# A change to a kernel

A Trainium2 kernel in raw Bass. Each change is traced through the code before it is run; then its result is given, and at the end why.

## The inputs

From the reference program:

~~~python
kernel_name = 'mk_cond_seq_d4_seqx_r8_7ae296'
~~~

The reference program's inputs, by name, type and shape:

~~~text
x: float32 [32, 128, 144]
cond_1152: float32 [32, 144]
L0_cond_g1: float32 [1]
L0_cond_g2: float32 [1]
L0_cond_qkv_w: float32 [432, 144]
L0_cond_qkv_b: float32 [432]
L0_cond_qg: float32 [1]
L0_cond_kg: float32 [1]
L0_cond_proj_w: float32 [144, 144]
L0_cond_proj_b: float32 [144]
L0_cond_fc1_w: float32 [576, 144]
L0_cond_fc1_b: float32 [576]
L0_cond_fc2_w: float32 [144, 576]
L0_cond_fc2_b: float32 [144]
L0_cond_ada_w: float32 [864, 144]
L0_cond_ada_b: float32 [864]
L1_cond_w_qkv: float32 [144, 432]
L1_cond_b_qkv: float32 [432]
L1_cond_w_proj: float32 [144, 144]
L1_cond_b_proj: float32 [144]
L1_cond_w_fc1: float32 [144, 576]
L1_cond_b_fc1: float32 [576]
L1_cond_w_fc2: float32 [576, 144]
L1_cond_b_fc2: float32 [144]
L1_cond_w_ada: float32 [144, 864]
L1_cond_b_ada: float32 [864]
L2_cond_qkv_w: float32 [144, 432]
L2_cond_qkv_b: float32 [432]
L2_cond_out_w: float32 [144, 144]
L2_cond_out_b: float32 [144]
L2_cond_w1: float32 [144, 576]
L2_cond_b1: float32 [576]
L2_cond_w2: float32 [576, 144]
L2_cond_b2: float32 [144]
L2_cond_ada_w: float32 [144, 864]
L2_cond_ada_b: float32 [864]
L3_cond_qkv_w: float32 [144, 432]
L3_cond_qkv_b: float32 [432]
L3_cond_proj_w: float32 [144, 144]
L3_cond_proj_b: float32 [144]
L3_cond_fc1_w: float32 [144, 576]
L3_cond_fc1_b: float32 [576]
L3_cond_fc2_w: float32 [576, 144]
L3_cond_fc2_b: float32 [144]
L3_cond_ada_w: float32 [144, 864]
L3_cond_ada_b: float32 [864]
~~~

## The kernel

This version passes the check below. Parts that the changes do not touch are left out, as marked.

~~~python
from contextlib import ExitStack
import concourse.bass as bass
from concourse import mybir
F32 = mybir.dt.float32
BF16 = mybir.dt.bfloat16
ALU = mybir.AluOpType
ACT = mybir.ActivationFunctionType
AX_X = mybir.AxisListType.X
LAYERS = 4
FLOW = "aaat"
KINDS = "a" * LAYERS
SEQS, TOK, DIM = 32, 128, 144
HEADS = 16
HD = DIM // HEADS
HIDDEN = 4 * DIM
REM = DIM - 128
COPIES = 7
REM_ROWS = COPIES * REM
MID_ROW, LOW_ROW, BIAS_ROW = 64, 96, 48
GB = 4
GT = GB * TOK
H1_BUFS = 3
GROUPS = SEQS // GB
NG = LAYERS * GROUPS
QKM = 96
QKT = 2 * DIM // QKM
FCT = 5
FCM = [128, 128, 128, 128, 64]
Q_PARTS = (0, 0, 0, 1, 1, 2)
K_PARTS = (1, 0, 2, 0, 1, 0)
PARTS = len(Q_PARTS) * HD
HALF = 64
MASK_ROW = PARTS
MAX_ROW = HALF - 2
MASKED = -1e20
BLOCKS, SAME = 16, TOK // 16
STACK_LOADS = 4
PIECES = 8
LAST_STORE = 4 * 3 - 1
O_ROW = 96
CH = 4
CHUNKS = HEADS // CH
STEPS = GB * CHUNKS
CHUNK_ORDER = (0, 2, 1, 3)
PBUFS = 4
def layer_of(g):
    return g // GROUPS
def flow_of(g):
    return FLOW[layer_of(g)]
def place_of(i):
    b, k = divmod(i, CHUNKS)
    return b, CHUNK_ORDER[k]
def first_seq(g):
    return (g % GROUPS) * GB
def ok(g):
    return 0 <= g < NG
def flow_is(g, flow):
    return ok(g) and flow_of(g) == flow
def normed_heads(g):
    return ok(g) and layer_of(g) == 0
USES = {
# ... lines 62 to 72 left out
}
for _i in range(STEPS):
    USES[f"S{_i}"] = ("score", _i % 2, "max_done", _i)
for _T in range(QKT):
    USES[f"Q{_T}"] = ("score", 0, "qk_taken", _T)
    USES[f"X{_T}"] = ("score", (0, 1, 1)[_T], "qk_scaled", _T)
BANK = {name: use[:2] for name, use in USES.items()}
def uses_of(g):
    J, L, M, P, Q = g + 1, g + 2, g + 3, g - 1, g - 2
    scores = {pair: [(f"S{2 * pair}", of), (f"S{2 * pair + 1}", of)] for pair, of in
              ((0, J), (1, J), (2, J), (3, J), (4, J), (5, g), (6, g), (7, g))}
    t, late = flow_is(J, "t"), normed_heads(L)
    order = [("T2_0", Q), ("OD2", P), ("Q1", L), ("T2_1", Q)]
    order += scores[5] + ([("V1", g)] if flow_is(g, "a") else []) + ([("V0", J)] if t else [])
    order += [("Q2", L), ("OD3", P), ("mT2", g)] + ([("V1", J)] if t else [])
    order += [("F0", Q), ("F1", Q)] + scores[6] + [("F2", Q), ("F3", Q)] + scores[7] + [("F4", Q)]
# ... lines 89 to 94 left out
BODIES = range(-3, NG + 3)
USE_BEFORE = {}
# ... lines 97 to 101 left out
W_COLS = 3 * DIM + HIDDEN
ONES = 8
CONSTS = 4 + 1 + QKM // HEADS + 2 + 1 + 1
MASKS = 6 + 2 + 3
PER_GROUP = {
    "exp_table": 1, "gelu_table": 1,
    "n1_stats": GB, "n1_aggr": GB, "n1_var": 3, "n1_rstd": 1, "n1_ready": GB + 1,
    "n2_stats": GB, "n2_aggr": GB, "n2_var": 3, "n2_rstd": 1, "n2_ready": GB + 1,
    "h1_parts": 4, "h2_parts": 4,
    "t1_done": 2, "t2_done": 2,
    "h1_ready": 8, "h2_ready": 8,
    "qk_done": QKT, "qk_taken": QKT, "qk_high": QKT, "qk_mid": QKT, "qk_low": QKT,
    "v_done": 2, "v_ready": 2,
    "score_done": STEPS, "max_done": STEPS, "max_high": GB, "max_low": GB,
    "mT_done": GB, "mT_copied": GB,
    "st_done": STEPS, "exp_done": STEPS, "pv_done": STEPS,
    "o_copied": GB, "o_tok_done": GB, "o_recip": GB, "o_normed": GB, "o_flip_done": GB, "oT_ready": GB,
    "proj_done": 2, "proj_gated": 2, "x_attn": 2,
    "fc1_done": FCT, "gelu_ready": FCT, "fc2_done": 2, "mlp_gated": 2, "x_mlp": 2,
    "mods1": 2, "mods2": 2,
    "v_mixed": 4, "ordered_q": PIECES // 2, "ordered_q_late": PIECES // 2, "ordered_k": PIECES,
    "qk_rest": QKT, "qk_sq": QKT, "norm_done": 1, "norm_max": 1, "norm_ln": 1, "norm_exp": 1, "norm_y2": 1, "norm_t": 1,
    "norm_y": 1, "spread_done": QKT, "qk_scaled": QKT,
}
PER_GROUP_DMA = {"parts_stored": 4 * 3, "stack_loaded": STACK_LOADS, "m_loaded0": 2, "m_loaded1": 2, "m_loaded2": 2,
                 "m_loaded3": 2, "gates0_loaded": 1, "gates1_loaded": 1,
                 "v_stored": GB, "v_loaded": 1}
TOKEN_ONLY = {"v_mixed", "ordered_q", "ordered_q_late", "ordered_k", "v_stored", "v_loaded"}
FIRST_TOKEN_GROUP = FLOW.index("t") * GROUPS
GELU = [ACT.Gelu_apprx_tanh, ACT.Gelu_apprx_tanh, ACT.Gelu_apprx_tanh, ACT.Gelu]
def blocks_kernel(nc, t, out):
    ctx = ExitStack()
    with ctx:
        def sb(name, shape, dt=F32):
            return ctx.enter_context(nc.sbuf_tensor(name, shape, dt))
        def ps(name):
            return ctx.enter_context(nc.psum_tensor(name, [128, 512], F32))
        x = sb("x", [128, SEQS, DIM])
        w_h = [sb(f"w_h{l}", [128, W_COLS]) for l in range(LAYERS)]
        w_h_rem = [sb(f"w_h_rem{l}", [128, W_COLS], BF16) for l in range(LAYERS)]
        w_o = [sb(f"w_o{l}", [128, DIM]) for l in range(LAYERS)]
        w_o_rem = [sb(f"w_o_rem{l}", [128, DIM]) for l in range(LAYERS)]
        w_f2 = [sb(f"w_f2{l}", [128, FCT, DIM]) for l in range(LAYERS)]
        mod_main = sb("mod_main", [128, LAYERS, 4, SEQS])
        mod_rem = sb("mod_rem", [REM_ROWS, LAYERS, 4, SEQS])
# ... lines 147 to 169 left out
        HALF_STACK = HEADS * GT // 2 // 2
# ... lines 171 to 234 left out
        stack_dram = [nc.dram_tensor(f"stack_dram{i}", [2, HALF, HEADS, GT], BF16, kind="Internal").ap() for i in range(2)]
        gates_dram = nc.dram_tensor("gates_dram", [LAYERS, 2, SEQS, DIM], F32, kind="Internal").ap()
        v_dram = nc.dram_tensor("v_dram", [2, HEADS, GT // 2, HD], F32, kind="Internal").ap()
        S = {name: ctx.enter_context(nc.semaphore(name)) for name in [*PER_GROUP, *PER_GROUP_DMA]}
        setup = {name: ctx.enter_context(nc.semaphore("set_" + name)) for name in (
# ... lines 240 to 242 left out
        def need(eng, name, g, k):
            unit, n = (1, PER_GROUP[name]) if name in PER_GROUP else (16, PER_GROUP_DMA[name])
            if name in TOKEN_ONLY:
                g = g - FIRST_TOKEN_GROUP
            value = unit * (n * g + k + 1)
            if value > 0 and g < NG:
                eng.wait_ge(S[name], value)
        def bank_of(use):
            at, i = BANK[use]
            return banks[at][i]
        def rows_of(g, b):
            return x[:, first_seq(g) + b, :]
        def pair_of(g, h):
            at = first_seq(g) + 2 * h
            return x[:, at:at + 2, :].rearrange("p b n -> p (b n)")
        def columns_of(tile, flow, b):
            if flow == "a":
                return tile[:, b * TOK:(b + 1) * TOK].rearrange("p (t f e) -> p t f e", f=2, e=BLOCKS // 2)
            return tile[:, :].rearrange("p (f t b e) -> p b t f e", f=2, t=SAME, b=GB)[:, b]
        def by_halves(tile):
            return tile.rearrange("p (t f e) -> p t f e", f=2, e=BLOCKS // 2)
        def score_columns(s, g, c, b, j, rows):
            at = c // 2 * HALF
            room = stack[g % 2][s][at:at + rows, :]
            e = (CH * c + j) % (HEADS // 2)
            if flow_of(g) == "a":
                return room.rearrange("p (h n) -> p h n", h=HEADS // 2)[:, e, b * TOK:(b + 1) * TOK]
            return room.rearrange("p (e n) -> p e n", n=TOK)[:, b * (BLOCKS // 2) + e, :]
        def piece_of(g, s, k):
            n = 2 * BLOCKS // PIECES
            return (stack[g % 2][s].rearrange("p (c m) -> p c m", m=TOK)[:, k * n:(k + 1) * n, :],
                    stage[s].rearrange("p (m c) -> p c m", m=TOK)[:, k * n:(k + 1) * n, :])
        @block.sync
        def _(eng):
# ... lines 277 to 295 left out
            def load_gates(g, w):
                if not ok(g):
                    return
                need(eng, ("proj_gated", "mlp_gated")[w], g - 1, 1)
                at = first_seq(g)
                src = gates_dram[layer_of(g), w, at:at + GB].rearrange("b n -> (b n)")
                eng.dma_start(gates[:, w, :, :].rearrange("p b n -> p (b n)"), src.partition_broadcast(128))\
                   .then_inc(S[f"gates{w}_loaded"], 16)
            def store_parts(L):
                if not ok(L):
                    return
                for i, (part, ready) in enumerate(((part_high, "qk_high"), (part_mid, "qk_mid"),
                                                   (part_low, "qk_low"))):
                    need(eng, ready, L, QKT - 1)
                    if i == 0:
                        need(eng, "stack_loaded", L - 2, STACK_LOADS - 1)
                    for s, T, p0, p1 in ((0, 0, 0, QKM), (0, 1, 0, DIM - QKM), (1, 1, DIM - QKM, QKM), (1, 2, 0, QKM)):
                        copies = (Q_PARTS, K_PARTS)[s]
# ... lines 314 to 324 left out
                            eng.dma_start(dst, src).then_inc(S["parts_stored"], 16)
            def load_stack(L):
                if not ok(L):
                    return
                need(eng, "parts_stored", L, LAST_STORE)
                if flow_of(L) == "a":
                    if L == 1:
                        eng.wait_ge(setup["split"], 7 * LAYERS)
                    need(eng, "st_done", L - 2, STEPS - 1)
                    for s in range(2):
                        for f in range(2):
                            eng.dma_start(stack[L % 2][s][f * HALF:(f + 1) * HALF, :],
                                          stack_dram[L % 2][s, :, f * HEADS // 2:(f + 1) * HEADS // 2, :]
                                          .rearrange("r h n -> r (h n)")).then_inc(S["stack_loaded"], 16)
                    return
                need(eng, "ordered_q", L - 1, PIECES // 2 - 1)
                need(eng, "ordered_q_late", L - 1, PIECES // 2 - 1)
                need(eng, "ordered_k", L - 1, PIECES - 1)
                for s in range(2):
                    for f in range(2):
                        eng.dma_start(stage[s][f * HALF:(f + 1) * HALF, :].rearrange("r (h n) -> r h n", h=HEADS),
                                      stack_dram[L % 2][s, :, :, f * GT // 2:(f + 1) * GT // 2])\
                           .then_inc(S["stack_loaded"], 16)
            def mask_on(L):
                need(eng, "stack_loaded", L - 2, STACK_LOADS - 1)
                eng.dma_start(stack_dram[L % 2][0, MASK_ROW:MASK_ROW + SAME], mask_q[:, :]
                              .rearrange("p (o n) -> p o n", o=1).broadcast_to([SAME, HEADS, GT]))\
                   .then_inc(setup["mask_on"], 16)
                eng.wait_ge(setup["mask_on"], 16 * (L - FIRST_TOKEN_GROUP + 1))
            def store_values(J):
                if not flow_is(J, "t"):
                    return
                for i in range(GB):
                    need(eng, "v_ready", J, i // 2)
                    if i == 0:
                        need(eng, "v_loaded", J - 1, 0)
                    n = i % 2 * TOK
                    eng.dma_start(v_dram[i // 2, :, n:n + TOK, :].rearrange("h t d -> t h d"),
                                  v_tok[:, i, :].rearrange("p (h d) -> p h d", d=HD)).then_inc(S["v_stored"], 16)
            def load_values(J):
                if not flow_is(J, "t"):
                    return
                need(eng, "v_stored", J, GB - 1)
                need(eng, "v_mixed", J - 1, 3)
                eng.dma_start(v_mix[:, :, :].rearrange("p (f b) n -> p f (b n)", f=2),
                              v_dram.rearrange("f h t d -> f (h t d)").rearrange("f (r c) -> r f c", r=128))\
                   .then_inc(S["v_loaded"], 16)
            def load_max(g, b):
                if not flow_is(g, "a"):
                    return
                need(eng, "mT_copied", g, b)
                if b == 0:
                    need(eng, "stack_loaded", g, STACK_LOADS - 1)
                for f in range(2):
                    at = f * HALF
                    row = f * HALF + MAX_ROW
                    eng.dma_start(stack[g % 2][0][row:row + 2, :].rearrange("r (h n) -> r h n", n=GT)
                                  [:, :, b * TOK:(b + 1) * TOK], max_T[at:at + HEADS, b, :]).then_inc(S[f"m_loaded{b}"], 16)
            def store_out(g):
                if not ok(g) or layer_of(g) < LAYERS - 1:
                    return
                need(eng, "x_mlp", g, 1)
                at = first_seq(g)
                eng.dma_start(out[at:at + GB].rearrange("b t d -> t b d"), x[:, at:at + GB, :])\
                   .then_inc(setup["out"], 16)
            eng.wait_ge(setup["pads"], 64)
            eng.wait_ge(setup["mods_done"], LAYERS)
            def body(g):
                J, L = g + 1, g + 2
                if L in (FIRST_TOKEN_GROUP, FIRST_TOKEN_GROUP + 1):
                    mask_on(L)
                load_max(g, 2)
                store_values(J)
                if not normed_heads(L):
                    store_parts(L)
                load_max(g, 3)
                store_out(g - 3)
                load_gates(g, 0)
                load_values(J)
                load_max(J, 0)
                load_gates(g - 1, 1)
                if normed_heads(L) and not normed_heads(g + 3):
                    store_parts(L)
                load_max(J, 1)
                if normed_heads(L) and normed_heads(g + 3):
                    store_parts(L)
                load_stack(L)
# ... lines 412 to 415 left out
        def _(eng):
# ... lines 417 to 458 left out
            def mods_of(g, i):
                if not ok(g):
                    return
                need(eng, ("h1_ready", "h2_ready")[i], g - 1, 7)
                at = first_seq(g)
                name = ("mods1", "mods2")[i]
                eng.tensor_copy(mods[i][:, :, :], mod_main[:, layer_of(g), 2 * i:2 * i + 2, at:at + GB])\
                   .then_inc(S[name], 1)
                eng.tensor_copy(mods_rem[i][:, :, :], mod_rem[:, layer_of(g), 2 * i:2 * i + 2, at:at + GB])\
                   .then_inc(S[name], 1)
            def rstd_of(g, i):
                if not ok(g):
                    return
                need(eng, ("n1_var", "n2_var")[i], g, 2)
                need(eng, ("n1_ready", "n2_ready")[i], g - 1, GB - 1)
                eng.tensor_tensor(rstd[i][:, :], var[i][:, :], neg_half[:, :], ALU.pow)\
                   .then_inc(S[("n1_rstd", "n2_rstd")[i]], 1)
            def add_mlp(g, h):
                if not ok(g):
                    return
                need(eng, "mlp_gated", g, h)
                eng.tensor_tensor(pair_of(g, h), pair_of(g, h), gated[1][:, h, :], ALU.add).then_inc(S["x_mlp"], 1)
            def low(L, T):
                if not ok(L):
                    return
                need(eng, "qk_mid", L, T)
                if T == 0:
                    need(eng, "parts_stored", L - 1, LAST_STORE)
                eng.tensor_tensor(part_low[:, T, :], qk_rest[:, T, :], part_mid[:, T, :], ALU.subtract)\
                   .then_inc(S["qk_low"], 1)
            def order_keys(g, b):
                if not flow_is(g, "t"):
                    return
                need(eng, "stack_loaded", g, STACK_LOADS - 1)
                if b == 0:
                    need(eng, "st_done", g - 2, STEPS - 1)
                for k in (2 * b, 2 * b + 1):
                    eng.tensor_copy(*piece_of(g, 1, k)).then_inc(S["ordered_k"], 1)
            eng.wait_ge(setup["mods_kept"], 2 * LAYERS + 1)
            def body(g):
                J, L, M, P, Q = g + 1, g + 2, g + 3, g - 1, g - 2
                if not normed_heads(L):
                    low(L, 1)
                    low(L, 2)
                mods_of(P, 1)
                mods_of(M, 0)
                order_keys(J, 0)
                rstd_of(M, 0)
                order_keys(J, 1)
                add_mlp(Q, 0)
                rstd_of(P, 1)
                order_keys(J, 2)
                order_keys(J, 3)
                add_mlp(Q, 1)
                if normed_heads(L):
                    for T in range(QKT):
                        low(L, T)
                if not normed_heads(M):
                    low(M, 0)
            for g in BODIES:
                body(g)
        @block.scalar
        def _(eng):
            eng.wait_ge(setup["c"], 32)
            eng.activation(c_exp[:, 0, :], cT[:, :], ACT.Exp, scale=-1.0).then_inc(setup["c_exp"], 1)
            eng.activation(c_exp_rem[:, 0, :], cT_rem[0:REM, :], ACT.Exp, scale=-1.0)\
               .then_inc(setup["c_exp"], 1)
            for h in range(4):
                n = SEQS // 4
                eng.dma_start(x[:, h * n:(h + 1) * n, :], t["x"][h * n:(h + 1) * n].rearrange("b t d -> t b d"))\
# ... lines 529 to 544 left out
            for l in range(LAYERS):
                eng.wait_ge(setup["mods_done"], l + 1)
                eng.activation(gate_rows[:, l, :], mod_banks[l][1][0:SEQS, 0:2 * DIM], ACT.Copy if l else ACT.Tanh)\
                   .then_inc(setup["gates_kept"], 1)
            def first_use(name, g, func):
                need(eng, name, g - 1, 0)
                k = ("exp_table", "gelu_table").index(name)
                eng.activation(table_use[:, 1 + k:2 + k], table_use[:, 0:1], func).then_inc(S[name], 1)
            def modulated(g, i, h):
# ... lines 554 to 570 left out
                for b in (2 * h, 2 * h + 1):
                    c = (b % 2) * 256
                    eng.activation(columns_of((h1T[g % H1_BUFS], h2T)[i], flow, b), by_halves(bank[:, c:c + TOK]), ACT.Identity,
                                   bias=mods[i][:, 0, b:b + 1], scale=mods[i][:, 1, b:b + 1])\
                       .then_inc(S[("h1_ready", "h2_ready")[i]], 1)
            def exponentials(g, pair):
                if not ok(g):
                    return
                for i in (2 * pair, 2 * pair + 1):
                    need(eng, "st_done", g, i)
                    if i >= PBUFS:
                        need(eng, "pv_done", g, i - PBUFS)
                    else:
                        need(eng, "pv_done", g - 1, i - PBUFS + STEPS)
                    eng.activation(probs[:, i % PBUFS, :], st_bank[i % 2][:, :], ACT.Exp, scale=float(HD) ** -0.5)\
                       .then_inc(S["exp_done"], 1)
            def square(L, T):
                need(eng, "qk_taken", L, T)
                if T == 0:
                    need(eng, "qk_low", L - 1, QKT - 1)
                eng.activation(qk_sq[:, T, :], qk_raw[:, T, :], ACT.Square).then_inc(S["qk_sq"], 1)
            def norm_log(L):
                need(eng, "norm_max", L, 0)
                eng.activation(norm_t[:, 0, :], norm2, ACT.Ln).then_inc(S["norm_ln"], 1)
            def norm_root(L):
                need(eng, "norm_ln", L, 0)
                eng.activation(norm_y[:, 0, :], norm_t[:, 0, :], ACT.Exp, scale=-0.5)\
                   .then_inc(S["norm_exp"], 1)
            def high(L, T):
                if not ok(L):
                    return
                if T == 0:
                    need(eng, "parts_stored", L - 1, LAST_STORE)
                if normed_heads(L):
                    need(eng, "qk_scaled", L, T)
                    src = qk_raw[:, T, :]
                else:
                    need(eng, "qk_done", L, T)
                    src = bank_of(f"Q{T}")[0:QKM, :]
                eng.activation(part_high[:, T, :], src, ACT.Copy).then_inc(S["qk_high"], 1)
            def values(J, h):
                need(eng, "v_done", J, h)
                bank = bank_of(f"V{h}")[:, 0:2 * DIM]
                if flow_of(J) == "t":
                    need(eng, "v_stored", J - 1, GB - 1)
                    eng.activation(v_tok[:, 2 * h:2 * h + 2, :].rearrange("p b n -> p (b n)"), bank, ACT.Copy)\
                       .then_inc(S["v_ready"], 1)
                    return
                need(eng, "pv_done", J - 1, 8 * h + 7)
                eng.activation(v_aug[:, 2 * h:2 * h + 2, :, 0:HD],
                               bank.rearrange("p (b h d) -> p b h d", b=2, d=HD), ACT.Copy)\
                   .then_inc(S["v_ready"], 1)
            def mixed_values(J, h):
                if not flow_is(J, "t"):
                    return
                need(eng, "v_loaded", J, 0)
                need(eng, "pv_done", J - 1, 8 * h + 7)
                n = BLOCKS // 2
                for f in range(2):
                    src = v_mix[:, 2 * f:2 * f + 2, :].rearrange("p i n -> p (i n)").rearrange("p (b e d) -> p b e d", b=GB, d=HD)
                    eng.activation(v_aug[:, 2 * h:2 * h + 2, f * n:(f + 1) * n, 0:HD], src[:, 2 * h:2 * h + 2], ACT.Copy)\
                       .then_inc(S["v_mixed"], 1)
            def order_queries(g, b):
                if not flow_is(g, "t"):
                    return
                need(eng, "stack_loaded", g, STACK_LOADS - 1)
                if b == 2:
                    need(eng, "st_done", g - 2, STEPS - 1)
                for k in (2 * b, 2 * b + 1):
                    out_piece, in_piece = piece_of(g, 0, k)
                    eng.activation(out_piece, in_piece, ACT.Copy).then_inc(S["ordered_q_late"], 1)
            def copy_max(g, b):
                if not ok(g):
                    return
                need(eng, "mT_done", g, b)
                if g and flow_of(g - 1) == "a":
                    need(eng, f"m_loaded{b}", g - 1, 1)
                else:
                    need(eng, "st_done", g - 1, (b + 1) * CHUNKS - 1)
                n = HALF + HEADS
                eng.activation(max_T[0:n, b, :], bank_of(f"mT{b}").bitcast(BF16)[0:n, 0:TOK], ACT.Copy)\
                   .then_inc(S["mT_copied"], 1)
            def copy_o(g, b):
                if not ok(g):
                    return
                need(eng, "pv_done", g, (b + 1) * CHUNKS - 1)
                if b >= 2:
                    need(eng, "o_tok_done", g, b - 2)
                else:
                    need(eng, "o_tok_done", g - 1, b + 2)
                eng.activation(o_feat[:, b % 2, :], o_bank[b % 2][:, :], ACT.Copy).then_inc(S["o_copied"], 1)
            def copy_oT(g, b):
                if not ok(g):
                    return
                need(eng, "o_flip_done", g, b)
                need(eng, "proj_done", g - 1, b // 2)
                bank = bank_of(f"OD{b}")
                eng.activation(oT_rem[O_ROW:O_ROW + REM, b * TOK:(b + 1) * TOK],
                               bank[O_ROW:O_ROW + REM, TOK:2 * TOK], ACT.Copy)
                eng.activation(oT[:, b * TOK:(b + 1) * TOK], bank[:, 0:TOK], ACT.Copy).then_inc(S["oT_ready"], 1)
            def gelus(g, tiles):
                if not ok(g):
                    return
                need(eng, "fc2_done", g - 1, 1)
                for T in tiles:
                    need(eng, "fc1_done", g, T)
                    m = FCM[T]
                    eng.activation(gelu[0:m, T, :], bank_of(f"F{T}")[0:m, :], GELU[layer_of(g)])\
                       .then_inc(S["gelu_ready"], 1)
# ... lines 680 to 683 left out
            def body(g):
                J, L, M, P, Q = g + 1, g + 2, g + 3, g - 1, g - 2
# ... lines 686 to 695 left out
                modulated(Q, 1, 1)
                if flow_is(g, "a"):
                    values(g, 1)
                if flow_is(J, "t"):
                    values(J, 0)
                copy_oT(P, 3)
# ... lines 702 to 704 left out
                exponentials(g, 2)
                if flow_is(J, "t"):
                    values(J, 1)
                if ok(Q):
                    first_use("gelu_table", Q, GELU[layer_of(Q)])
                gelus(Q, (0, 1))
                copy_o(g, 0)
                gelus(Q, (2,))
                if late:
                    for T in range(QKT):
                        square(L, T)
                gelus(Q, (3, 4))
                if late:
                    norm_log(L)
                if ok(Q):
                    first_use("exp_table", Q, ACT.Exp)
                exponentials(g, 3)
                if late:
                    norm_root(L)
                copy_max(g, 3)
                exponentials(g, 4)
                copy_oT(g, 0)
                copy_o(g, 1)
                modulated(M, 0, 0)
                exponentials(g, 5)
                modulated(M, 0, 1)
                if flow_is(J, "a"):
                    values(J, 0)
                order_queries(J, 2)
                copy_max(J, 0)
                exponentials(g, 6)
                if late:
                    high(L, 0)
                    high(L, 1)
                copy_oT(g, 1)
                copy_o(g, 2)
                order_queries(J, 3)
                exponentials(g, 7)
                if late:
                    high(L, 2)
                if not normed_heads(M):
                    high(M, 0)
                copy_max(J, 1)
            for g in BODIES:
                body(g)
        @block.vector
        def _(eng):
            eng.memset(stage_room[:, :], 0.0).then_inc(setup["stage_clear"], 1)
            for l in range(LAYERS):
                eng.memset(w_o_rem[l][:, :], 0.0).then_inc(setup["stage_clear"], 1)
            eng.memset(oT_rem[0:O_ROW, :], 0.0).then_inc(setup["ones"], 1)
            for buf in (*h1T_rem, h2T_rem, oT_rem[O_ROW:128]):
                eng.memset(buf[:, :], 1.0).then_inc(setup["ones"], 1)
            eng.memset(gelu[64:128, FCT - 1, :], 1.0).then_inc(setup["ones"], 1)
            eng.memset(table_use[:, :], 0.0).then_inc(setup["ones"], 1)
            eng.memset(v_aug[:, :, :, :], 1.0).then_inc(setup["ones"], 1)
            eng.wait_ge(setup["c_exp"], 2)
            eng.tensor_scalar(c_exp[:, 1, :], c_exp[:, 0, :], 1.0, None, ALU.add).then_inc(setup["silu"], 1)
            eng.tensor_scalar(c_exp_rem[:, 1, :], c_exp_rem[:, 0, :], 1.0, None, ALU.add).then_inc(setup["silu"], 1)
            eng.memset(silu_rem[:, :], 1.0).then_inc(setup["silu"], 1)
            eng.wait_ge(setup["silu"], 3)
# ... lines 766 to 780 left out
            def statistics(g, i):
                if not ok(g):
                    return
                pre = ("n1", "n2")[i]
                if i == 0:
                    need(eng, "x_mlp", g - GROUPS, 1)
                else:
                    need(eng, "x_attn", g, 1)
                need(eng, pre + "_ready", g - 1, GB - 1)
                for b in range(GB):
                    eng.bn_stats(stats[i][:, b, :], rows_of(g, b)).then_inc(S[pre + "_stats"], 1)
                need(eng, pre + "_stats", g, GB - 1)
                for b in range(GB):
                    eng.bn_aggr(moments[i][:, b, :], stats[i][:, b, :]).then_inc(S[pre + "_aggr"], 1)
                need(eng, pre + "_aggr", g, GB - 1)
                if layer_of(g) == 0:
                    eng.tensor_tensor(mean_sq[i][:, 0, :], moments[i][:, :, 0], moments[i][:, :, 0], ALU.mult)\
                       .then_inc(S[pre + "_var"], 1)
                    need(eng, pre + "_var", g, 0)
                    eng.tensor_tensor(mean_sq[i][:, 1, :], mean_sq[i][:, 0, :], moments[i][:, :, 1], ALU.add)\
                       .then_inc(S[pre + "_var"], 1)
                    need(eng, pre + "_var", g, 1)
                    eng.tensor_scalar(var[i][:, :], mean_sq[i][:, 1, :], float(DIM), 1e-24, ALU.mult, ALU.max)\
                       .then_inc(S[pre + "_var"], 1)
                else:
                    eng.tensor_scalar(var[i][:, :], moments[i][:, :, 1], 1e-6, None, ALU.add)\
                       .then_inc(S[pre + "_var"], 3)
# ... lines 808 to 848 left out
            def raw(L, T):
                need(eng, "qk_done", L, T)
                need(eng, "qk_high", L - 1, T)
                need(eng, "qk_rest", L - 1, T)
                eng.tensor_copy(qk_raw[:, T, :], bank_of(f"Q{T}")[0:QKM, :]).then_inc(S["qk_taken"], 1)
            def norm_floor(L):
                need(eng, "norm_done", L, 0)
                need(eng, "norm_y", L - 1, 0)
                eng.tensor_scalar(norm2, bank_of("N")[0:2 * HEADS, :], 1e-24, None, ALU.max)\
                   .then_inc(S["norm_max"], 1)
            def newton_square(L):
                need(eng, "norm_exp", L, 0)
                eng.tensor_tensor(norm_t[:, 1, :], norm_y[:, 0, :], norm_y[:, 0, :], ALU.mult)\
                   .then_inc(S["norm_y2"], 1)
            def newton(L):
                need(eng, "norm_y2", L, 0)
                eng.scalar_tensor_tensor(out=norm_t[:, 0, :], in0=norm_t[:, 1, :], scalar=-0.5,
                                         in1=norm2, op0=ALU.mult, op1=ALU.mult)\
                   .then_inc(S["norm_t"], 1)
                need(eng, "norm_t", L, 0)
                need(eng, "spread_done", L - 1, QKT - 1)
                eng.scalar_tensor_tensor(out=norm_y[:, 1, :], in0=norm_t[:, 0, :], scalar=1.5,
                                         in1=norm_y[:, 0, :], op0=ALU.add, op1=ALU.mult)\
                   .then_inc(S["norm_y"], 1)
            def fit(L, T):
                need(eng, "spread_done", L, T)
                need(eng, "qk_sq", L, T)
                eng.tensor_tensor(qk_raw[:, T, :], qk_raw[:, T, :], bank_of(f"X{T}")[0:QKM, :], ALU.mult)\
                   .then_inc(S["qk_scaled"], 1)
# ... lines 878 to 894 left out
            def mid_or_raw(L, T):
                if normed_heads(L):
                    raw(L, T)
                else:
                    mid(L, T)
            def maxima_of(g, pair):
                if not ok(g):
                    return
                for i in (2 * pair, 2 * pair + 1):
                    b, c = place_of(i)
                    need(eng, "score_done", g, i)
                    if c == 0:
                        need(eng, "max_low", g - 1, b)
                    eng.tensor_reduce(maxima[:, b, CH * c:CH * c + CH],
                                      bank_of(f"S{i}")[:, :].rearrange("p (h k) -> p h k", h=CH), AX_X, ALU.max)\
                       .then_inc(S["max_done"], 1)
            def split_max(g, b):
                if not ok(g):
                    return
                need(eng, "max_done", g, (b + 1) * CHUNKS - 1)
                need(eng, "mT_done", g - 1, b)
                parts = max_parts[:, b, :].rearrange("p (f r) -> p f r", f=2)[:, :, 0:HEADS]\
                    .rearrange("p f (i h) -> p f i h", i=2)
                full = maxima[:, b, :].rearrange("p (f h) -> p f h", f=2)
                eng.tensor_copy(parts[:, :, 0, :], full).then_inc(S["max_high"], 1)
                need(eng, "max_high", g, b)
                eng.tensor_tensor(parts[:, :, 1, :], full, parts[:, :, 0, :], ALU.subtract).then_inc(S["max_low"], 1)
            def divide(g, b):
                if not ok(g):
                    return
                need(eng, "o_tok_done", g, b)
                o = o_bank[b % 2][:, :].rearrange("p (h r) -> p h r", r=32)
                before = (g, b - 2) if b >= 2 else (g - 1, b + 2)
                need(eng, "o_normed", *before)
                need(eng, "o_flip_done", *before)
                eng.reciprocal(o_recip[:, b % 2, :].rearrange("p (h r) -> p h r", r=1), o[:, :, HD:HD + 1])\
                   .then_inc(S["o_recip"], 1)
                need(eng, "o_recip", g, b)
                eng.tensor_tensor(o_tok[:, b % 2, :].rearrange("p (h d) -> p h d", d=HD), o[:, :, 0:HD],
                                  o_recip[:, b % 2, :].rearrange("p (h r) -> p h r", r=1)
                                  .broadcast_to([128, HEADS, HD]), ALU.mult).then_inc(S["o_normed"], 1)
            def order_queries(g, b):
                if not flow_is(g, "t"):
                    return
                need(eng, "stack_loaded", g, STACK_LOADS - 1)
                if b == 0:
                    need(eng, "st_done", g - 2, STEPS - 1)
                for k in (2 * b, 2 * b + 1):
                    eng.tensor_copy(*piece_of(g, 0, k)).then_inc(S["ordered_q"], 1)
            def residual(g, h, which):
                if not ok(g):
                    return
                done, gated_name, x_name, use = (
                    ("proj_done", "proj_gated", "x_attn", "PJ"), ("fc2_done", "mlp_gated", "x_mlp", "M"))[which]
                need(eng, done, g, h)
                if h == 0:
                    need(eng, f"gates{which}_loaded", g, 0)
                need(eng, x_name, g - 1, h)
                if which == 0:
                    need(eng, "x_mlp", g - GROUPS, h)
                    need(eng, "n1_ready", g, GB - 1)
                else:
                    need(eng, "n2_ready", g, GB - 1)
                eng.tensor_tensor(gated[which][:, h, :], bank_of(f"{use}{h}")[:, 0:2 * DIM],
                                  gates[:, which, 2 * h:2 * h + 2, :].rearrange("p b n -> p (b n)"), ALU.mult)\
                   .then_inc(S[gated_name], 1)
            def add_attention(g, h):
                if not ok(g):
                    return
                need(eng, "proj_gated", g, h)
                eng.tensor_tensor(pair_of(g, h), pair_of(g, h), gated[0][:, h, :], ALU.add).then_inc(S["x_attn"], 1)
# ... lines 966 to 1003 left out
            eng.wait_ge(setup["pads"], 64)
            def body(g):
                J, L, M, P, Q = g + 1, g + 2, g + 3, g - 1, g - 2
                late = normed_heads(L)
                if ok(L):
                    mid_or_raw(L, 1)
                if normed_heads(J) and late:
                    mid(J, 2)
                maxima_of(g, 5)
                divide(P, 3)
                split_max(g, 2)
                last_parts(Q, 1)
                if ok(L):
                    mid_or_raw(L, 2)
                order_queries(J, 0)
                maxima_of(g, 6)
                statistics(M, 0)
                maxima_of(g, 7)
                split_max(g, 3)
                if late:
                    norm_floor(L)
                residual(P, 1, 0)
                add_attention(P, 1)
                maxima_of(J, 0)
                divide(g, 0)
                normalise(M, 0)
                order_queries(J, 1)
                residual(Q, 0, 1)
                if late:
                    newton_square(L)
                maxima_of(J, 1)
                if late:
                    newton(L)
                split_max(J, 0)
                if not late:
                    statistics(P, 1)
                maxima_of(J, 2)
                divide(g, 1)
                if late:
                    fit(L, 0)
                    fit(L, 1)
                    statistics(P, 1)
                maxima_of(J, 3)
                if late:
                    normalise(P, 1)
                last_parts(M, 0)
                residual(Q, 1, 1)
                if late:
                    mid(L, 0)
                    fit(L, 2)
                    if normed_heads(M):
                        raw(M, 0)
                split_max(J, 1)
                if not late:
# ... lines 1058 to 1072 left out
        def _(eng):
            turn = iter([use for g in BODIES for use in uses_of(g)])
            def take(use, g):
                assert next(turn) == (use, g), (use, g)
                before = USE_BEFORE[use, g]
                if before is not None:
                    _, _, name, k = USES[before[0]]
                    need(eng, name, before[1], k)
                return bank_of(use)
# ... lines 1082 to 1099 left out
            def flip_rows(g, i, h):
                if not ok(g):
                    return
                need(eng, ("n1_ready", "n2_ready")[i], g, GB)
                bank = take(("T1_", "T2_")[i] + str(h), g)
                for b in (0, 1):
                    src = normed[i][:, 2 * h + b, :]
                    eng.transpose(bank[:, b * 256:b * 256 + TOK], src[:, 0:128], ident[:, :])
                    ins = eng.transpose(bank[0:REM_ROWS, b * 256 + TOK:(b + 1) * 256],
                                        normed_last[i][:, 2 * h + b, :], ident[:, :])
                ins.then_inc(S[("t1_done", "t2_done")[i]], 1)
            def queries_keys(L, T):
                if not ok(L):
                    return
                l = layer_of(L)
                cols = slice(W_QK + T * QKM, W_QK + (T + 1) * QKM)
                need(eng, "h1_ready", L, 7)
                bank = take(f"Q{T}", L)[0:QKM, :]
                eng.matmul(bank, w_h[l][:, cols], h1T[L % H1_BUFS][:, :], start=True, stop=False)
                need(eng, "h1_parts", L, 3)
                eng.matmul(bank, w_h_rem[l][:, cols], h1T_rem[L % H1_BUFS][:, :], start=False, stop=True)\
                   .then_inc(S["qk_done"], 1)
            def head_norms(L):
                bank = take("N", L)
                for T in range(QKT):
                    need(eng, "qk_sq", L, T)
                    ins = eng.matmul(bank[0:2 * HEADS, :], pick[:, T, :], qk_sq[:, T, :], start=T == 0, stop=T == QKT - 1)
                ins.then_inc(S["norm_done"], 1)
            def spread_norms(L, T):
                need(eng, "norm_y", L, 0)
                eng.matmul(take(f"X{T}", L)[0:QKM, :], spread[:, T * QKM:(T + 1) * QKM], norm_y[:, 1, :],
                           start=True, stop=True).then_inc(S["spread_done"], 1)
            def values(J, h):
                bank = take(f"V{h}", J)
                l = layer_of(J)
                for b in range(2):
                    tok = slice((2 * h + b) * TOK, (2 * h + b + 1) * TOK)
                    o = bank[:, b * DIM:(b + 1) * DIM]
                    cols = slice(W_V, W_V + DIM)
                    eng.matmul(o, h1T[J % H1_BUFS][:, tok], w_h[l][:, cols], start=True, stop=False)
                    ins = eng.matmul(o, h1T_rem[J % H1_BUFS][:, tok], w_h_rem[l][:, cols], start=False, stop=True)
                ins.then_inc(S["v_done"], 1)
            def scores(g, pair):
                if not ok(g):
                    return
                steps = (2 * pair, 2 * pair + 1)
                if flow_of(g) == "t" and pair % 2 == 0:
                    need(eng, "ordered_q" if pair < 4 else "ordered_q_late", g, pair % 4 + 1)
                    need(eng, "ordered_k", g, pair + 1)
                elif pair == 0:
                    need(eng, "stack_loaded", g, STACK_LOADS - 1)
                bank = [take(f"S{i}", g) for i in steps]
                for j in range(CH):
                    for i in steps:
                        b, c = place_of(i)
                        ins = eng.matmul(bank[i % 2][:, j * TOK:(j + 1) * TOK],
                                         score_columns(0, g, c, b, j, MAX_ROW), score_columns(1, g, c, b, j, MAX_ROW),
                                         start=True, stop=True)
                        if j == CH - 1:
                            ins.then_inc(S["score_done"], 1)
            def flip_max(g, b):
                if not ok(g):
                    return
                need(eng, "max_low", g, b)
                n = HALF + HEADS
                eng.transpose(take(f"mT{b}", g).bitcast(BF16)[0:n, 0:TOK], max_parts[:, b, 0:n], ident_b[:, :])\
                   .then_inc(S["mT_done"], 1)
            def shifted_scores(g, pair):
                if not ok(g):
                    return
                steps = (2 * pair, 2 * pair + 1)
                b = steps[0] // CHUNKS
                if pair % 2 == 0 and flow_of(g) == "a":
                    need(eng, f"m_loaded{b}", g, 1)
                elif pair % 2 == 0:
                    need(eng, "mT_copied", g, b)
                for i in steps:
                    if i >= 2:
                        need(eng, "exp_done", g, i - 2)
                    else:
                        need(eng, "exp_done", g - 1, i - 2 + STEPS)
                for j in range(CH):
                    for i in steps:
# ... lines 1183 to 1185 left out
                        if j == CH - 1 and flow_of(g) == "a":
                            ins.then_inc(S["st_done"], 1)
                    for i in steps if flow_of(g) == "t" else ():
                        b, c = place_of(i)
# ... lines 1190 to 1193 left out
                        if j == CH - 1:
                            ins.then_inc(S["st_done"], 1)
            def weighted_values(g, pair):
                if not ok(g):
                    return
                for i in (2 * pair, 2 * pair + 1):
                    b, c = place_of(i)
                    need(eng, "exp_done", g, i)
                    if c == 0:
                        if flow_of(g) == "a":
                            need(eng, "v_ready", g, b // 2)
                        else:
                            need(eng, "v_mixed", g, 2 * (b // 2) + 1)
                        if b >= 2:
                            need(eng, "o_normed", g, b - 2)
# ... lines 1209 to 1215 left out
            def o_to_tokens(g, b):
                if not ok(g):
                    return
                need(eng, "o_copied", g, b)
                for c in range(CHUNKS):
                    ins = eng.transpose(o_bank[b % 2][:, c * TOK:(c + 1) * TOK],
                                        o_feat[:, b % 2, c * TOK:(c + 1) * TOK], ident[:, :])
                ins.then_inc(S["o_tok_done"], 1)
            def flip_o(g, b):
                if not ok(g):
                    return
                need(eng, "o_normed", g, b)
                src = o_tok[:, b % 2, :]
                bank = take(f"OD{b}", g)
                eng.transpose(bank[:, 0:TOK], src[:, 0:128], ident[:, :])
                eng.transpose(bank[0:O_ROW + REM, TOK:2 * TOK], src[:, 128 - O_ROW:DIM], ident[:, :])\
                   .then_inc(S["o_flip_done"], 1)
            def project(g, h):
                if not ok(g):
                    return
                need(eng, "oT_ready", g, 2 * h + 1)
                bank = take(f"PJ{h}", g)
                l = layer_of(g)
                for b in range(2):
                    tok = slice((2 * h + b) * TOK, (2 * h + b + 1) * TOK)
                    o = bank[:, b * DIM:(b + 1) * DIM]
                    eng.matmul(o, oT[:, tok], w_o[l][:, :], start=True, stop=False)
                    ins = eng.matmul(o, oT_rem[:, tok], w_o_rem[l][:, :], start=False, stop=True)
                ins.then_inc(S["proj_done"], 1)
# ... lines 1245 to 1279 left out
            def body(g):
                J, L, M, P, Q = g + 1, g + 2, g + 3, g - 1, g - 2
                late, tokens = normed_heads(L), flow_is(J, "t")
                shifted_scores(g, 0)
                weighted_values(P, 7)
# ... lines 1285 to 1291 left out
                o_to_tokens(P, 3)
                if flow_is(g, "a"):
                    values(g, 1)
                if tokens:
# ... lines 1296 to 1327 left out
                o_to_tokens(g, 1)
                if flow_is(J, "a"):
                    values(J, 0)
                if late:
# ... lines 1332 to 1356 left out
def kernel(**inputs):
# ... lines 1358 to 1389 left out
    for name, a in arrays.items():
        a = np.ascontiguousarray(a)
        feeds[f"in_{name}"] = a
        aps[name] = nc.dram_tensor(f"in_{name}", a.shape, mybir.dt.from_np(a.dtype), kind="ExternalInput").ap()
    out = nc.dram_tensor("out_x", (SEQS, TOK, DIM), F32, kind="ExternalOutput").ap()
# ... lines 1395 to 1398 left out
~~~

## The check

Each version is built for the chip and then run in the instruction-level simulator with its race detector on. The run must end, and the outputs must be finite and agree with the reference within bounds. A version can fail by a data race, a semaphore race, a deadlock, NaN or inf, wrong values, a read of memory that it has not written, or a refusal by the build. The simulator fills memory that was never written with NaN and refuses most reads of bytes that still belong to an earlier tile.

## Change 1, to the kernel above

~~~diff
--- before.py
+++ after.py
@@ -119,7 +119,7 @@
     "proj_done": 2, "proj_gated": 2, "x_attn": 2,
     "fc1_done": FCT, "gelu_ready": FCT, "fc2_done": 2, "mlp_gated": 2, "x_mlp": 2,
     "mods1": 2, "mods2": 2,
-    "v_mixed": 4, "ordered_q": PIECES // 2, "ordered_q_late": PIECES // 2, "ordered_k": PIECES,
+    "v_mixed": 4, "ordered_q": PIECES // 2, "ordered_q_late": PIECES // 2, "ordered_k_even": PIECES // 2, "ordered_k_odd": PIECES // 2,
     "qk_rest": QKT, "qk_sq": QKT, "norm_done": 1, "norm_max": 1, "norm_ln": 1, "norm_exp": 1, "norm_y2": 1, "norm_t": 1,
     "norm_y": 1, "spread_done": QKT, "qk_scaled": QKT,
 }
@@ -339,7 +339,8 @@
                     return
                 need(eng, "ordered_q", L - 1, PIECES // 2 - 1)
                 need(eng, "ordered_q_late", L - 1, PIECES // 2 - 1)
-                need(eng, "ordered_k", L - 1, PIECES - 1)
+                need(eng, "ordered_k_even", L - 1, PIECES // 2 - 1)
+                need(eng, "ordered_k_odd", L - 1, PIECES // 2 - 1)
                 for s in range(2):
                     for f in range(2):
                         eng.dma_start(stage[s][f * HALF:(f + 1) * HALF, :].rearrange("r (h n) -> r h n", h=HEADS),
@@ -486,14 +487,6 @@
                     need(eng, "parts_stored", L - 1, LAST_STORE)
                 eng.tensor_tensor(part_low[:, T, :], qk_rest[:, T, :], part_mid[:, T, :], ALU.subtract)\
                    .then_inc(S["qk_low"], 1)
-            def order_keys(g, b):
-                if not flow_is(g, "t"):
-                    return
-                need(eng, "stack_loaded", g, STACK_LOADS - 1)
-                if b == 0:
-                    need(eng, "st_done", g - 2, STEPS - 1)
-                for k in (2 * b, 2 * b + 1):
-                    eng.tensor_copy(*piece_of(g, 1, k)).then_inc(S["ordered_k"], 1)
             eng.wait_ge(setup["mods_kept"], 2 * LAYERS + 1)
             def body(g):
                 J, L, M, P, Q = g + 1, g + 2, g + 3, g - 1, g - 2
@@ -502,13 +495,9 @@
                     low(L, 2)
                 mods_of(P, 1)
                 mods_of(M, 0)
-                order_keys(J, 0)
                 rstd_of(M, 0)
-                order_keys(J, 1)
                 add_mlp(Q, 0)
                 rstd_of(P, 1)
-                order_keys(J, 2)
-                order_keys(J, 3)
                 add_mlp(Q, 1)
                 if normed_heads(L):
                     for T in range(QKT):
@@ -639,6 +628,15 @@
                 for k in (2 * b, 2 * b + 1):
                     out_piece, in_piece = piece_of(g, 0, k)
                     eng.activation(out_piece, in_piece, ACT.Copy).then_inc(S["ordered_q_late"], 1)
+            def order_keys(g, b):
+                if not flow_is(g, "t"):
+                    return
+                need(eng, "stack_loaded", g, STACK_LOADS - 1)
+                if b == 1:
+                    need(eng, "st_done", g - 2, STEPS - 1)
+                for k in (2 * b, 2 * b + 1):
+                    out_piece, in_piece = piece_of(g, 1, k)
+                    eng.activation(out_piece, in_piece, ACT.Copy).then_inc(S["ordered_k_odd"], 1)
             def copy_max(g, b):
                 if not ok(g):
                     return
@@ -722,6 +720,7 @@
                 if late:
                     norm_root(L)
                 copy_max(g, 3)
+                order_keys(J, 1)
                 exponentials(g, 4)
                 copy_oT(g, 0)
                 copy_o(g, 1)
@@ -745,6 +744,7 @@
                 if not normed_heads(M):
                     high(M, 0)
                 copy_max(J, 1)
+                order_keys(J, 3)
             for g in BODIES:
                 body(g)
         @block.vector
@@ -941,6 +941,14 @@
                     need(eng, "st_done", g - 2, STEPS - 1)
                 for k in (2 * b, 2 * b + 1):
                     eng.tensor_copy(*piece_of(g, 0, k)).then_inc(S["ordered_q"], 1)
+            def order_keys(g, b):
+                if not flow_is(g, "t"):
+                    return
+                need(eng, "stack_loaded", g, STACK_LOADS - 1)
+                if b == 0:
+                    need(eng, "st_done", g - 2, STEPS - 1)
+                for k in (2 * b, 2 * b + 1):
+                    eng.tensor_copy(*piece_of(g, 1, k)).then_inc(S["ordered_k_even"], 1)
             def residual(g, h, which):
                 if not ok(g):
                     return
@@ -1018,6 +1026,7 @@
                 order_queries(J, 0)
                 maxima_of(g, 6)
                 statistics(M, 0)
+                order_keys(J, 0)
                 maxima_of(g, 7)
                 split_max(g, 3)
                 if late:
@@ -1037,6 +1046,7 @@
                 split_max(J, 0)
                 if not late:
                     statistics(P, 1)
+                order_keys(J, 2)
                 maxima_of(J, 2)
                 divide(g, 1)
                 if late:
@@ -1145,7 +1155,7 @@
                 steps = (2 * pair, 2 * pair + 1)
                 if flow_of(g) == "t" and pair % 2 == 0:
                     need(eng, "ordered_q" if pair < 4 else "ordered_q_late", g, pair % 4 + 1)
-                    need(eng, "ordered_k", g, pair + 1)
+                    need(eng, ("ordered_k_even", "ordered_k_odd")[pair // 2 % 2], g, pair // 4 * 2 + 1)
                 elif pair == 0:
                     need(eng, "stack_loaded", g, STACK_LOADS - 1)
                 bank = [take(f"S{i}", g) for i in steps]
~~~

### Trace

**Step 1. The hunks in order.**
- Hunk 1: in `PER_GROUP`, `"ordered_k": PIECES` (8 per group) becomes `"ordered_k_even": PIECES // 2` and `"ordered_k_odd": PIECES // 2` (4 each). `S` gains one semaphore net.
- Hunk 2: `load_stack` on sync waits for the two new names at `L - 1`, index 3, before it overwrites `stage`.
- Hunk 3: gpsimd's `order_keys` definition is removed, with its waits on `stack_loaded` and `st_done`.
- Hunk 4: the four gpsimd calls of `order_keys(J, b)` are removed.
- Hunk 5: scalar gets `order_keys`, Copy activations over `stack[g % 2][1]` and `stage[1]`, incrementing `ordered_k_odd`.
- Hunks 6 and 7: scalar calls `order_keys(J, 1)` after `copy_max(g, 3)` and `order_keys(J, 3)` after `copy_max(J, 1)`.
- Hunk 8: vector gets `order_keys` with `tensor_copy`, incrementing `ordered_k_even`.
- Hunks 9 and 10: vector calls `order_keys(J, 0)` after `statistics(M, 0)` and `order_keys(J, 2)` before `maxima_of(J, 2)`.
- Hunk 11: `scores` on the tensor engine picks one of the two names by `pair // 2 % 2`, index `pair // 4 * 2 + 1`.

**Step 2. Constants.** `FLOW = "aaat"`, `GROUPS = 32 // 4 = 8`, `NG = 32`, `FIRST_TOKEN_GROUP = 3 * 8 = 24`. Token groups are 24 to 31, eight of them. `BODIES` runs from -3 to 34.

**Step 3. Do the pieces split as the counts say?** `order_keys(g, b)` handles k = 2b and 2b + 1. Vector's b = 0, 2 gives pieces 0, 1, 4, 5, which is 4 increments per token group. Scalar's b = 1, 3 gives pieces 2, 3, 6, 7, also 4. Eight pieces in all are covered once, and the per-group counts of 4 agree. This part is consistent.

**Step 4. Does the index in `scores` pick the right piece within a group?** The wait runs for even pairs. Pair 0: even, index 1, two increments, pieces 0 and 1. Pair 2: odd, index 1, pieces 2 and 3. Pair 4: `4 // 2 % 2 = 0`, even, index 3, pieces 4 and 5. Pair 6: odd, index 3, pieces 6 and 7. The old wait was `pair + 1` on eight pieces, so pair 2 asked for four pieces. The tensor engine has already waited for pair 0 in its own order, so the within-group selection matches.

**Step 5. How does `need` turn a group and index into a value?** The lines are:
`unit, n = (1, PER_GROUP[name]) if name in PER_GROUP ...`
`if name in TOKEN_ONLY: g = g - FIRST_TOKEN_GROUP`
`value = unit * (n * g + k + 1)`
`if value > 0 and g < NG: eng.wait_ge(S[name], value)`
Semaphores that are only incremented in token groups depend on the subtraction of 24. The set is
`TOKEN_ONLY = {"v_mixed", "ordered_q", "ordered_q_late", "ordered_k", "v_stored", "v_loaded"}`.
No hunk touches this line. Hunk 1 ends at the closing brace of `PER_GROUP`; hunk 2 starts far below. So `"ordered_k"` stays in the set, now unused by the printed code, and neither `"ordered_k_even"` nor `"ordered_k_odd"` is in it. The question is whether any wait on them is reached with the unreduced group.

**Step 6. First such wait: `load_stack` on sync.** It is called in every body as `load_stack(L)`, L = g + 2. For an "a" group it returns before the changed lines, so L = 0 to 23 never reaches them. The first token L is 24, in body g = 22. There the waits are:
- `ordered_q`, g = 23: reduced to -1, value `4 * -1 + 4 = 0`, skipped.
- `ordered_q_late`: the same, 0, skipped.
- `ordered_k_even`, g = 23, not reduced: value `4 * 23 + 3 + 1 = 96`, and 23 < 32, so `eng.wait_ge(S["ordered_k_even"], 96)` is issued.
Under the old name the value was `8 * -1 + 8 = 0` and no wait was issued.

**Step 7. Can `ordered_k_even` reach 96?** Its only printed increment is in vector's `order_keys`, by 1 per piece, guarded by `if not flow_is(g, "t"): return`. At body 22 none has happened: the first `order_keys(J, 0)` that passes the guard has J = 24, body g = 23. That one first needs `stack_loaded` for group 24 (`16 * (4 * 24 + 4) = 1600`), whose last four increments come from the very loads that sync is blocked in front of. So the semaphore stays at 0. Even with all eight token groups run, it would total 8 * 4 = 32, below 96. The wait cannot be satisfied on any schedule.

**Step 8. What follows from sync stopping?** Sync is stuck in body 22 with `stage` for group 24 not loaded. Vector waits in `order_queries(J, 0)` of body 23 on `stack_loaded` for 24, scalar in its own `order_keys(24, 1)` or earlier. The tensor engine's `scores(24, 0)` waits for `ordered_q` and would then wait for `ordered_k_even` at `4 * 24 + 1 + 1 = 98`, also out of reach. The remaining stores, including `store_out(g - 3)` for layer 3, are behind the stuck wait on sync. Nothing else increments these names in what is printed.

**Step 9. Could something fail before that?** The new copies run only for token groups, and these stand behind the blocked load, so no new access of `stack` or `stage` takes place first. A race between them cannot appear earlier. Legality: `piece_of` gives SBUF operands on both sides; scalar's Copy and vector's `tensor_copy` are the forms already used for the query pieces, and the Trainium skill's ScalarE page lists a plain copy among that engine's operations. The removed gpsimd block incremented only `ordered_k`, and all printed waits on that name have been renamed. `S` is built from `PER_GROUP`, so the new names exist and raise no key error. One semaphore more stays within the 256 on the core, of which some are reserved, as far as the printed names show.

**Step 10. The `st_done` waits.** Vector waits at b = 0 and scalar at b = 1, each the first key piece on its engine, for `st_done` of `g - 2`; gpsimd's single wait thus has a copy on each engine. This closes as a pair, though neither is reached for a token group.

**Step 11. Left-out lines.** Parts of `body`, `shifted_scores` and `store_parts` are not printed; the finding rests on `need`, `TOKEN_ONLY`, `load_stack` and the increments, which are.

**Step 12. Weighing.** One fault is certain on every schedule: the renamed semaphores have lost their membership in `TOKEN_ONLY`, so sync asks for 96 at `load_stack(24)` while the count is 0 and can never exceed 32. The run is expected to stop there with sync, vector, scalar and tensor engine waiting on each other. No race or wrong value is expected to be met earlier. The forecast is a deadlock.

Verdict before the run: it deadlocks (chance of passing: 2 in 100).

### Result

The version deadlocked.

~~~text
DeadlockException: Deadlock detected!
simulate(): machine quiescent with 8 timeline(s) still parked — deadlock:
  Core 0: SP waits for DVE, DVE waits for SP.
  Core 0: SP is stuck at I-1016 (EventSemaphore, just before kernel.py:346): ordered_k_even (Sem153) is 0 and must be >= 96. DVE I-11830 (TensorCopy, kernel.py:951) would add 1, but comes 18 instructions after I-11807, where DVE is stuck; 31 more instructions would add to it. What has yet to be added would bring it only to 32.
  Core 0: DVE is stuck at I-11807 (EventSemaphore, just before kernel.py:943): stack_loaded (Sem167) is 1536 and must be >= 1600. SP I-1017 (DMACopy, kernel.py:346) would add 16, but comes 1 instruction after I-1016, where SP is stuck; 31 more instructions would add to it.
  Core 0: ACT is stuck at I-5690 (Activation, kernel.py:676): fc1_done (Sem143) is 109 and must be >= 110. PE I-23614 (Matmult, kernel.py:1268) would add 1, but comes 11 instructions after I-23601, where PE is stuck; 50 more instructions would add to it.
  Core 0: PL is stuck at I-1974 (EventSemaphore, just before kernel.py:475): n1_var (Sem104) is 78 and must be >= 81. DVE I-11827 (TensorScalarPtr, kernel.py:806) would add 3, but comes 16 instructions after I-11807, where DVE is stuck; 5 more instructions would add to it.
  Core 0: PE is stuck at I-23601 (EventSemaphore, just before kernel.py:1165): max_done (Sem126) is 380 and must be >= 381. DVE I-11812 (TensorReduce, kernel.py:908) would add 1, but comes 4 instr
~~~

## Trying a fix

Steps 5 to 7 found it: SP is stuck on ordered_k_even, 0 against 96, with 32 the most attainable; DVE in turn lacks stack_loaded 1600, having 1536. The repair puts both new names in TOKEN_ONLY, which also cures the waits on ordered_k_odd and those in scores.

~~~diff
--- before.py
+++ after.py
@@ -127,5 +127,5 @@
                  "m_loaded3": 2, "gates0_loaded": 1, "gates1_loaded": 1,
                  "v_stored": GB, "v_loaded": 1}
-TOKEN_ONLY = {"v_mixed", "ordered_q", "ordered_q_late", "ordered_k", "v_stored", "v_loaded"}
+TOKEN_ONLY = {"v_mixed", "ordered_q", "ordered_q_late", "ordered_k_even", "ordered_k_odd", "v_stored", "v_loaded"}
 FIRST_TOKEN_GROUP = FLOW.index("t") * GROUPS
 GELU = [ACT.Gelu_apprx_tanh, ACT.Gelu_apprx_tanh, ACT.Gelu_apprx_tanh, ACT.Gelu]
~~~

For group 24 both waits in load_stack become value 0 and are skipped; scores(24, 0) asks for 2, which vector supplies, and later groups count in fours. The remaining risk is an order cycle, now that the next load also waits for scalar's last pieces behind copy_max(J, 1), or a race in a left-out line. Pieces, st_done waits and counts agree in the printed lines, so a pass is likely. Chance of passing: 87 in 100.

The patched version passed the check.

The run confirms that the one-line patch clears the stall and that the check finds no order cycle or race behind it; the patched version was not run on a chip. The patch cures the fault: the waits now ask for counts that the increments reach. It gives up no part of the split over scalar and vector and adds no wait beyond those the change wrote.

## Why change 1 failed

The rule is in the kernel's own `need`: a name whose increments begin with the first token group must be in `TOKEN_ONLY`, or its waits count 24 groups that never add to it. Before the change, `"ordered_k"` was in that set, and this protected the same lines. A chip would hang too: the Trainium skill's page on debugging hangs lists unsatisfiable semaphore waits as a cause.

The trace in hindsight. Steps 5 to 7 decided it, and their numbers hold against the message.

Step 8 does not hold where it says that "`scores(24, 0)` waits for `ordered_q`": PE is stuck earlier, on `max_done` at 381, which is 16 * 23 + 12 + 1. That is a step of group 23. For body 23, the printed part of the order in `uses_of` holds the last score pair of group 23 and no score pair of group 24; where those of group 24 stand is in the left-out lines. The 98 in that step is right as the value that `scores(24, 0)` would ask for, but PE never got there.

The patched version passed, so no second fault shows as far as the check reaches.

To carry over. When a per-group semaphore is split or renamed, look up every table keyed by its name, here `TOKEN_ONLY` as well as `PER_GROUP`, and compute the first wait's value against the total that its increments can reach.
